# A change to a kernel

A Trainium2 kernel in raw Bass. Each change is traced through the code before it is run; then its result is given, and at the end why.

## The inputs

From the reference program:

~~~python
kernel_name = 'mk_macaron_d1_jaxref_r4_e17090'
_drawn_inputs = setup_inputs
def setup_inputs(seed: int=0):
    np.random.seed(seed)
    _w = jnp.asarray
    def _L0_attn_setup():
        import jax, jax.numpy as jnp
        import numpy as np
        H = 16
        def _alibi_slopes(n):
            start = 2.0 ** (-2.0 ** (-(np.log2(n) - 3)))
            return np.array([start * start ** i for i in range(n)], dtype=np.float32)
        key = jax.random.key(seed)
        ks = jax.random.split(key, 6)
        B, L, C = (2, 512, 256)
        scale = 0.02
        return {'q': jax.random.normal(ks[0], (B, L, C), dtype=jnp.float32), 'Wq': jax.random.normal(ks[1], (C, C), dtype=jnp.float32) * scale, 'Wk': jax.random.normal(ks[2], (C, C), dtype=jnp.float32) * scale, 'Wv': jax.random.normal(ks[3], (C, C), dtype=jnp.float32) * scale, 'Wo': jax.random.normal(ks[4], (C, C), dtype=jnp.float32) * scale, 'bo': jax.random.normal(ks[5], (C,), dtype=jnp.float32) * scale}
    _L0_attn_in = _L0_attn_setup()
    def _L0_ffn_setup():
        import jax, jax.numpy as jnp
        import numpy as np
        DIM = 256
        HIDDEN = 768
        SCALE = 1.0 / 127.0
        def _dequant(w_int, dtype):
            return w_int.astype(dtype) * jnp.asarray(SCALE, dtype)
        key = jax.random.key(seed)
        k_x, k_g, k_u, k_d = jax.random.split(key, 4)
        x = jax.random.normal(k_x, (4, 512, DIM), dtype=jnp.float32)
        w_gate = jax.random.randint(k_g, (HIDDEN, DIM), -127, 128, dtype=jnp.int32)
        w_up = jax.random.randint(k_u, (HIDDEN, DIM), -127, 128, dtype=jnp.int32)
        w_down = jax.random.randint(k_d, (DIM, HIDDEN), -127, 128, dtype=jnp.int32)
        return {'x': x, 'w_gate': w_gate, 'w_up': w_up, 'w_down': w_down}
    _L0_ffn_in = _L0_ffn_setup()
    _d = {'L0_attn_q': _L0_attn_in['q'], 'L0_attn_Wq': _L0_attn_in['Wq'], 'L0_attn_Wk': _L0_attn_in['Wk'], 'L0_attn_Wv': _L0_attn_in['Wv'], 'L0_attn_Wo': _L0_attn_in['Wo'], 'L0_attn_bo': _L0_attn_in['bo'], 'L0_ffn_w_gate': _L0_ffn_in['w_gate'], 'L0_ffn_w_up': _L0_ffn_in['w_up'], 'L0_ffn_w_down': _L0_ffn_in['w_down']}
    _x0 = _d['L0_attn_q']
    _d['L0_attn_q'] = jax.random.normal(jax.random.fold_in(jax.random.key(seed), 1), (8, 512, 256), dtype=_x0.dtype)
    del _x0
    return _d
def setup_inputs(seed=0):
    import zlib
    import numpy as np
    out = dict(_drawn_inputs(seed))
    spreads = {}
    factors = {'L0_attn_Wq': 35.652,
     'L0_attn_Wk': 35.332,
     'L0_attn_Wv': 34.73,
     'L0_attn_Wo': 34.803,
     'L0_attn_bo': 64.0}
    for name, (base, spread) in spreads.items():
        noise = np.random.default_rng([zlib.crc32(name.encode()), seed]).standard_normal(out[name].shape)
        drawn = base * np.exp(spread * noise) if base else spread * noise
        out[name] = jnp.asarray(drawn.astype(out[name].dtype))
    for name, factor in factors.items():
        out[name] = (out[name] * factor).astype(out[name].dtype)
    return out
~~~

## The kernel

This version passes the check below. Parts that the changes do not touch are left out, as marked.

~~~python
from contextlib import ExitStack
import numpy as np
import concourse.bass as bass
from concourse import mybir
F32 = mybir.dt.float32
F32R = mybir.dt.float32r
I32 = mybir.dt.int32
ALU = mybir.AluOpType
ACT = mybir.ActivationFunctionType
P = 128
B, L, C = 8, 512, 256
H, D = 16, 16
FF = 768
TT = L // P
KC = C // P
FT = FF // P
QH = 4
NQ = H // QH
STEPS = 2 * TT
LEAD = 12
SEG = 64
NSEG = L // SEG
ROW_BIAS = 4 * D
ROW_MAX = ROW_BIAS + 4 * NSEG
ROWS = ROW_MAX + 2
DEQ = float(np.float32(1.0 / 127.0))
EPS = 1e-5
MAGIC = float(0x5F3759DF)
NEWTON = 3
LN_OPS = 4 + 4 + 3 + 3 * NEWTON
# ... lines 31 to 59 left out
FILLS = {
# ... lines 61 to 67 left out
ALL_FILLS = list(FILLS.values())
FILLS_BEFORE = ["qk0_next", "qk1_next", "qk2_next", "qk3_next", "v0_next", "v1_next", "max0_next"]
FIRST_FILLS = [f for f in ALL_FILLS if not f.endswith("_prev")]
LAST_FILLS = [f for f in ALL_FILLS if not f.endswith("_next") or f.startswith("xt")]
TAIL_FILLS = ["heads3_prev", "turn1_prev", "out0_prev", "out1_prev"]
def fill_no(b, name):
    if isinstance(b, int):
        if b < 0:
            return FILLS_BEFORE.index(name)
        if b == 0:
            return len(FILLS_BEFORE) + FIRST_FILLS.index(name)
        if b >= B - 1:
            until = len(FILLS_BEFORE) + len(FIRST_FILLS) + (B - 2) * len(ALL_FILLS)
            if b == B - 1:
                return until + LAST_FILLS.index(name)
            return until + len(LAST_FILLS) + TAIL_FILLS.index(name)
    return b * len(ALL_FILLS) + (
        len(FILLS_BEFORE) + len(FIRST_FILLS) - len(ALL_FILLS) + ALL_FILLS.index(name))
def build_program(nc, d_x, d_wgu, d_wdn, d_wqkv, d_wo, d_bo, d_qb, d_kb, d_diag, d_eye, d_out):
    d_parts = nc.dram_tensor("parts_scratch", (2, P, 2 * 2 * L), F32).ap()
    with ExitStack() as ctx:
        def sb(name, shape, dt=F32):
            return ctx.enter_context(nc.sbuf_tensor(name, shape, dt))
        def sem(name):
            return ctx.enter_context(nc.semaphore(name))
        x_sb = sb("x_sb", [P, B * TT * C])
        wgu = sb("wgu", [P, KC, 2 * FF])
        wdn = sb("wdn", [P, FT, C])
        wqkv = sb("wqkv", [P, KC, 3 * C])
        wo = sb("wo", [P, KC, C])
        bo = sb("bo", [P, C])
        eye = sb("eye", [P, P])
        diag = sb("diag", [P, H, P])
        q_aug = sb("q_aug", [P, H, L], F32R)
        k_aug = sb("k_aug", [P, H, L], F32R)
        v_aug = sb("v_aug", [P, TT, H, 2 * D])
        probs = sb("probs", [P, 2, QH, L])
        parts = sb("parts", [P, 2, 2, 2, L], F32R)
        xn = sb("xn", [P, TT, C])
        xnt = sb("xnt", [P, KC, L])
        v_new = sb("v_new", [P, TT, C])
        heads_t = sb("heads_t", [P, L])
        heads = sb("heads", [P, TT, C])
        att_t = sb("att_t", [P, KC, L])
        max_row = sb("max_row", [2 * QH, L], F32R)
        row_max = sb("row_max", [P, 2, TT, QH])
        max_in = sb("max_in", [P, TT, 2 * QH])
        den = sb("den", [P, TT, QH, 1])
        stats = sb("stats", [P, TT, 6])
        mean_var = sb("mean_var", [P, TT, 2])
        var = sb("var", [P, TT])
        rstd = sb("rstd", [P, TT])
        newton = sb("newton", [P, TT])
        flat = probs[:, :, :, :].rearrange("p a h q -> p (a h q)")
        hid = flat[:, 0:FT * L].rearrange("p (f q) -> p f q", f=FT)
        gated = flat[:, FT * L:(FT + 2) * L].rearrange("p (s q) -> p s q", s=2)
        ps = ctx.enter_context(nc.psum_tensor("ps", [P, 8, L], F32))
        scores_at, max_at, pv, misc = 0, 4, ps[:, 6, :], ps[:, 7, :]
        gate_at, up_at, turn_at, y_at = 0, 2, 4, 6
        misc_tiles = misc.rearrange("p (t c) -> p t c", t=2)
        x_in = [sem(f"x_loaded{b}") for b in range(B)]
        gu_in, dn_in, att_in, aug_in, stored = (sem(n) for n in ("gu_in", "dn_in", "att_in", "aug_in", "stored"))
        ln_step, xn_ready = sem("ln_step"), sem("xn_ready")
        ffn = [{n: sem(f"{n}_{w}") for n in ("turned", "xnt_ready", "gate_done", "up_done", "gated_ready",
                                             "hid_ready", "y_done", "y_used")} for w in ("a", "c")]
        ones_set, bo_added = sem("ones_set"), sem("bo_added")
        filled, drained, hi_ready = sem("filled"), sem("drained"), sem("hi_ready")
        s1_done, s1_used = sem("s1_done"), sem("s1_used")
        neg_hi, neg_ready = sem("neg_hi"), sem("neg_ready")
        aug_done = [sem(f"aug_done{n}") for n in range(2)]
        parts_out = sem("parts_out")
        max_moved = sem("max_moved")
        st_done, exp_done, fixed = sem("st_done"), sem("exp_done"), sem("fixed")
        pv_done, heads_t_ready, den_ready, v_ready = (sem(n) for n in ("pv_done", "heads_t_ready", "den_ready", "v_ready"))
        block = ctx.enter_context(nc.Block())
        def wait(eng, s, value):
            if not (isinstance(value, int) and value <= 0):
                eng.wait_ge(s, value)
        def turns(eng, body):
            body(0)
            with eng.Fori(1, B - 1) as b:
                body(b)
            body(B - 1)
        def first(b):
            return isinstance(b, int) and b == 0
        def last(b):
            return isinstance(b, int) and b == B - 1
# ... lines 155 to 159 left out
        def fill_parts(b, name):
            base = name.split("_")[0]
            seq = b + 1 if name.endswith("_next") else b - 1 if name.endswith("_prev") else b
            return seq, base[:-1], int(base[-1])
        @block.sync
        def _(sp):
            for b in range(B):
                sp.dma_start(x_sb[:, b * TT * C:(b + 1) * TT * C], d_x[b]).then_inc(x_in[b], 16)
                if b == 0:
                    sp.dma_start(eye[:], d_eye).then_inc(att_in, 16)
                if b == 1:
                    sp.dma_start(wqkv[:], d_wqkv.rearrange("(k p) n -> p k n", p=P)).then_inc(att_in, 16)
                    sp.dma_start(wo[:], d_wo.rearrange("(k p) n -> p k n", p=P)).then_inc(att_in, 16)
                    sp.dma_start(bo[:], d_bo.to_broadcast([P, C])).then_inc(att_in, 16)
            sp.dma_start(diag[:], d_diag).then_inc(att_in, 16)
            def put_parts(half):
                sp.dma_start(d_parts[half], parts[:, half, :, :, :].rearrange("p a b t -> p (a b t)").bitcast(F32)
                             ).then_inc(parts_out, 16)
            def get_rows(half, count):
                sp.wait_ge(parts_out, 16 * count)
                heads8 = slice(8 * half, 8 * half + 8)
                for rep in range(2):
                    for part in range(2):
                        for is_k, aug, r in ((0, q_aug, (2 * rep + part) * D), (1, k_aug, (2 * part + rep) * D)):
                            src = d_parts[half].rearrange("(h d) (a b t) -> d h a b t", d=D, a=2, b=2)
                            sp.dma_start(aug[r:r + D, heads8, :].bitcast(F32), src[:, :, is_k, part, :]
                                         ).then_inc(aug_done[half], 16)
            def move_max(quad, made):
                sp.wait_ge(drained, made + 1)
                for part in range(2):
                    sp.dma_start(q_aug[ROW_MAX + part:ROW_MAX + part + 1, quad * QH:(quad + 1) * QH, :].bitcast(F32),
                                 max_row[part * QH:(part + 1) * QH, :].bitcast(F32)).then_inc(max_moved, 16)
            for half in range(2):
                sp.wait_ge(drained, fill_no(-1, f"qk{2 * half + 1}_next") + 1)
                put_parts(half)
                get_rows(half, half + 1)
            move_max(0, fill_no(-1, "max0_next"))
            def turn(b):
                for n in range(NQ):
                    if n + 1 < NQ:
                        move_max(n + 1, fill_no(b, f"max{n + 1}"))
                    elif not last(b):
                        move_max(0, fill_no(b, "max0_next"))
                    if not last(b) and n == 1:
                        sp.wait_ge(st_done, b * (NQ * STEPS) + 2 * STEPS)
                        put_parts(0)
                        put_parts(1)
                        get_rows(0, 2 * b + 4)
                    if not last(b) and n == 3:
                        sp.wait_ge(st_done, b * (NQ * STEPS) + 4 * STEPS)
                        get_rows(1, 2 * b + 4)
            turns(sp, turn)
            def store(b):
                sp.wait_ge(ffn[1]["y_used"], 2 * b + 2)
                sp.dma_start(d_out[b], x_of(b, 0, TT)).then_inc(stored, 16)
            for b in range(B):
                store(b)
            sp.wait_ge(stored, 16 * B)
        @block.gpsimd
        def _(pool):
            pool.dma_start(wgu[:], d_wgu.rearrange("(k p) n -> p k n", p=P)).then_inc(gu_in, 16)
            pool.dma_start(wdn[:], d_wdn.rearrange("(k p) n -> p k n", p=P)).then_inc(dn_in, 16)
            pool.dma_start(q_aug[ROW_BIAS:ROW_MAX, :, :], d_qb).then_inc(aug_in, 16)
            pool.dma_start(k_aug[ROW_BIAS:ROWS, :, :],
                           d_kb.rearrange("r (o t) -> r o t", o=1).to_broadcast([ROWS - ROW_BIAS, H, L])
                           ).then_inc(aug_in, 16)
            nc.gpsimd.memset(v_aug[:], 1.0).then_inc(ones_set, 1)
            pool.wait_ge(ones_set, 1)
            def place_v(b, quad):
                nc.gpsimd.tensor_copy(
                    v_aug[:, :, quad * QH:(quad + 1) * QH, 0:D],
                    v_new[:, :, quad * QH * D:(quad + 1) * QH * D].rearrange("p t (g d) -> p t g d", g=QH),
                ).then_inc(v_ready, 1)
            pool.wait_ge(drained, fill_no(-1, "v1_next") + 1)
            for quad in range(3):
                place_v(0, quad)
            pool.wait_ge(att_in, 16 * 5)
            def add_bo(b):
                pool.wait_ge(xn_ready, TT * (B + b) + TT)
                for tile in range(TT):
# ... lines 240 to 265 left out
                            if (n, s) == (3, 4):
                                place_v(b + 1, 2)
            turns(pool, turn)
        @block.scalar
        def _(act):
            def ffn_turn(w, b):
                s = ffn[w]
                for f in range(FT):
                    act.wait_ge(s["gate_done"], FT * b + f + 1)
                    wait(act, s["hid_ready"], FT * b + f - 1)
                    nc.scalar.activation(gated[:, f % 2, :], ps[:, gate_at + f % 2, :], ACT.Silu, scale=DEQ
                                         ).then_inc(s["gated_ready"], 1)
                if not (w == 1 and last(b)):
                    turned(w, b + 1)
            def turned(w, b):
                s = ffn[w]
                act.wait_ge(s["turned"], 2 * b + 1 - 2 * w)
                nc.scalar.copy(xnt[:, 0, :], ps[:, turn_at, :]).then_inc(s["xnt_ready"], 1)
            turned(0, 0)
            turns(act, lambda b: ffn_turn(0, b))
            def drain(b, name):
                at = fill_no(b, name)
                seq, kind, part = fill_parts(b, name)
                if kind in ("heads", "out"):
                    return
                act.wait_ge(filled, at + 1)
                if kind == "xt":
                    nc.scalar.copy(xnt[:, part, :], misc).then_inc(drained, 1)
                elif kind == "qk":
                    half, is_k = part // 2, part % 2
                    if not (isinstance(seq, int) and seq == 0):
                        act.wait_ge(parts_out, 16 * 2 * seq)
                    nc.scalar.activation(parts[:, half, is_k, 0, :], misc, ACT.Copy,
                                         scale=1.0 if is_k else D ** -0.5).then_inc(hi_ready, 1)
                elif kind == "v":
                    if not (isinstance(seq, int) and seq == 0):
                        act.wait_ge(v_ready, NQ * seq)
                    nc.scalar.copy(v_new[:, 2 * part:2 * part + 2, :], misc_tiles).then_inc(drained, 1)
                elif kind == "max":
                    quad_no = seq * NQ + part
                    wait(act, max_moved, quad_no * (16 * 2))
                    nc.scalar.copy(max_row[:, :], misc[0:2 * QH, :]).then_inc(drained, 1)
                elif kind == "turn":
                    nc.scalar.copy(att_t[:, part, :], misc).then_inc(drained, 1)
            for name in FILLS_BEFORE:
                drain(-1, name)
            def take_heads(quad_no):
# ... lines 313 to 336 left out
        def _(dve):
# ... lines 338 to 366 left out
            def stats_ready(no):
                dve.wait_ge(ln_step, no * LN_OPS + TT)
            def turned(w, b):
                s = ffn[w]
                dve.wait_ge(s["turned"], 2 * b + 2 - 2 * w)
                nc.vector.tensor_copy(xnt[:, 1, :], ps[:, turn_at + 1, :]).then_inc(s["xnt_ready"], 1)
            def ffn_turn(w, b):
                s = ffn[w]
                then = (2 * w * B + b + 1, b + 1) if not last(b) else (B, 0) if w == 0 else None
                for f in range(FT):
                    dve.wait_ge(s["gated_ready"], FT * b + f + 1)
                    dve.wait_ge(s["up_done"], FT * b + f + 1)
                    if f == 0:
                        wait(dve, s["y_done"], 2 * b)
                    if then and f == 3:
                        stats_ready(then[0])
                        wait(dve, s["turned"], 2 * b + 2 - 2 * w)
                    nc.vector.scalar_tensor_tensor(hid[:, f, :], ps[:, up_at + f % 2, :], DEQ, gated[:, f % 2, :],
                                                   ALU.mult, ALU.mult).then_inc(s["hid_ready"], 1)
                    if then and f == 2:
                        if last(b):
# ... lines 388 to 400 left out
                ln_stats(0, 0, tile)
            stats_ready(0)
            ln_finish(0, 0)
            turned(0, 0)
            for b in range(1, B):
                dve.wait_ge(x_in[b], 16)
            turns(dve, lambda b: ffn_turn(0, b))
            dve.wait_ge(ffn[0]["y_used"], 2 * B)
# ... lines 409 to 423 left out
            def drain(b, name):
                at = fill_no(b, name)
                seq, kind, part = fill_parts(b, name)
                if kind == "qk":
                    half, is_k = part // 2, part % 2
                    dve.wait_ge(hi_ready, seq * 4 + part + 1)
                    nc.vector.scalar_tensor_tensor(parts[:, half, is_k, 1, :], misc, 1.0 if is_k else D ** -0.5,
                                                   parts[:, half, is_k, 0, :].bitcast(F32),
                                                   ALU.mult, ALU.subtract).then_inc(drained, 1)
                elif kind == "heads":
                    dve.wait_ge(filled, at + 1)
                    got = misc.rearrange("p (t g d) -> p t g d", t=TT, g=QH)
                    nc.vector.reciprocal(den[:, :, :, :], got[:, :, :, D:D + 1]).then_inc(den_ready, 1)
                    dve.wait_ge(den_ready, seq * NQ + part + 1)
                    nc.vector.tensor_tensor(
                        heads[:, :, part * QH * D:(part + 1) * QH * D].rearrange("p t (g d) -> p t g d", g=QH),
                        got[:, :, :, 0:D], den[:, :, :, :].to_broadcast([P, TT, QH, D]), ALU.mult
                    ).then_inc(drained, 1)
                elif kind == "out":
                    dve.wait_ge(filled, at + 1)
                    dve.wait_ge(bo_added, TT * (seq + 1))
                    xs = x_of(seq, 2 * part, 2)
                    nc.vector.tensor_tensor(xs, misc, xs, ALU.add).then_inc(drained, 1)
# ... lines 447 to 478 left out
        def _(pe):
            def matmul(out, lhs, rhs, start, stop, **k):
                return nc.tensor.matmul(out, lhs, rhs, start=start, stop=stop, **k)
            def turn_x(w, b):
                s = ffn[w]
                pe.wait_ge(xn_ready, TT * (2 * w * B + b + 1))
                if w == 1:
                    wait(pe, s["xnt_ready"], 2 * b - 2)
                else:
                    wait(pe, s["xnt_ready"], 2 * b)
                for k in range(KC):
                    for t in range(TT):
                        ins = nc.tensor.transpose(ps[:, turn_at + k, t * P:(t + 1) * P],
                                                  xn[:, t, k * P:(k + 1) * P], eye[:])
                    ins.then_inc(s["turned"], 1)
            def ffn_turn(w, b):
                s = ffn[w]
                if w == 0:
                    pe.wait_ge(s["xnt_ready"], 2 * b + 2)
                else:
                    wait(pe, s["xnt_ready"], 2 * b)
                for f in range(FT):
                    wait(pe, s["hid_ready"], FT * b + f - 1)
                    for which, at, done in ((0, gate_at, "gate_done"), (1, up_at, "up_done")):
                        for k in range(KC):
                            w0 = which * FF + f * P
                            ins = matmul(ps[:, at + f % 2, :], wgu[:, k, w0:w0 + P], xnt[:, k, :], k == 0, k == KC - 1)
                        ins.then_inc(s[done], 1)
                if not (w == 1 and last(b)):
                    turn_x(w, b + 1)
                wait(pe, s["y_used"], 2 * b)
                for f in range(FT):
                    pe.wait_ge(s["hid_ready"], FT * b + f + 1)
                    for t in range(TT):
                        out = ps[:, y_at + t // 2, (t % 2) * C:(t % 2 + 1) * C]
                        ins = matmul(out, hid[:, f, t * P:(t + 1) * P], wdn[:, f, :], f == 0 and t % 2 == 0,
                                     f == FT - 1, skip_group_check=True)
                        if f == FT - 1 and t % 2 == 1:
                            ins.then_inc(s["y_done"], 1)
            pe.wait_ge(att_in, 16 * 5)
            turn_x(0, 0)
            pe.wait_ge(gu_in, 16)
            pe.wait_ge(dn_in, 16)
            turns(pe, lambda b: ffn_turn(0, b))
            def fill(b, name):
                at = fill_no(b, name)
                seq, kind, part = fill_parts(b, name)
                wait(pe, drained, at)
# ... lines 527 to 529 left out
                        ins = nc.tensor.transpose(misc[:, t * P:(t + 1) * P], xn[:, t, part * P:(part + 1) * P], eye[:])
                elif kind == "qk":
                    w0 = (part % 2) * C + (part // 2) * P
                    for k in range(KC):
                        ins = matmul(misc, wqkv[:, k, w0:w0 + P], xnt[:, k, :], k == 0, k == KC - 1)
                elif kind == "v":
                    for t in range(2):
                        for k in range(KC):
                            tok = (2 * part + t) * P
                            ins = matmul(misc_tiles[:, t, :], xnt[:, k, tok:tok + P], wqkv[:, k, 2 * C:3 * C],
                                         k == 0, k == KC - 1)
                elif kind == "max":
                    pe.wait_ge(neg_ready, seq * NQ + part + 1)
                    for t in range(TT):
# ... lines 544 to 550 left out
                        ins = nc.tensor.transpose(misc[:, t * P:(t + 1) * P], heads[:, t, part * P:(part + 1) * P], eye[:])
                elif kind == "out":
                    for t in range(2):
                        for k in range(KC):
                            tok = (2 * part + t) * P
                            ins = matmul(misc_tiles[:, t, :], att_t[:, k, tok:tok + P], wo[:, k, :], k == 0, k == KC - 1)
                ins.then_inc(filled, 1)
            def scores_for_max(b, local):
                quad, u = (local // STEPS) % NQ, local % STEPS
                seq = b + local // (NQ * STEPS)
                h = quad * QH + u // 2
                if u == 0 and quad % 2 == 0:
                    pe.wait_ge(aug_done[quad // 2], (seq + 1) * (16 * 8))
                for i in range(2):
                    tile = 2 * (b * (NQ * STEPS) + local) + i
                    wait(pe, s1_used, tile - 1)
# ... lines 567 to 579 left out
            pe.wait_ge(ffn[0]["hid_ready"], FT * B)
            pe.wait_ge(ffn[0]["y_used"], 2 * B)
            pe.wait_ge(aug_in, 16 * 2)
            for name in FILLS_BEFORE[:-1]:
                fill(-1, name)
            for u in range(LEAD):
                scores_for_max(0, u)
# ... lines 587 to 617 left out
def kernel(**inputs):
    import concourse.bacc as bacc
    from concourse.bass_utils import run_bass_kernel_spmd
    def laid(a):
        return np.ascontiguousarray(a)
    x = np.asarray(inputs["L0_attn_q"])
    arrays = {
        "x_in": laid(x.reshape(B, TT, P, C).transpose(0, 2, 1, 3)).reshape(B, P, TT * C),
        "w_gate_up": laid(np.concatenate([np.asarray(inputs["L0_ffn_w_gate"]).T,
                                          np.asarray(inputs["L0_ffn_w_up"]).T], axis=1)),
        "w_down": laid(np.asarray(inputs["L0_ffn_w_down"]).T),
        "w_qkv": laid(np.concatenate([np.asarray(inputs[f"L0_attn_W{n}"]).T for n in "qkv"], axis=1)),
        "w_out": laid(np.asarray(inputs["L0_attn_Wo"]).T),
        "b_out": laid(np.asarray(inputs["L0_attn_bo"]).reshape(1, C)),
        **tables(),
    }
    nc = bacc.Bacc("TRN2", target_bir_lowering=False, num_devices=1)
    args = [nc.dram_tensor(n, a.shape, mybir.dt.from_np(a.dtype), kind="ExternalInput").ap() for n, a in arrays.items()]
    args.append(nc.dram_tensor("x_out", (B, P, TT * C), F32, kind="ExternalOutput").ap())
    build_program(nc, *args)
# ... lines 638 to 640 left out
~~~

## The check

Each version is built for the chip and then run in the instruction-level simulator with its race detector on. The run must end, and the outputs must be finite and agree with the reference within bounds. A version can fail by a data race, a semaphore race, a deadlock, NaN or inf, wrong values, a read of memory that it has not written, or a refusal by the build. The simulator fills memory that was never written with NaN and refuses most reads of bytes that still belong to an earlier tile.

## Change 1, to the kernel above

~~~diff
--- before.py
+++ after.py
@@ -24,6 +24,7 @@
 ROW_MAX = ROW_BIAS + 4 * NSEG
 ROWS = ROW_MAX + 2
 DEQ = float(np.float32(1.0 / 127.0))
+EXACT = 4096.0
 EPS = 1e-5
 MAGIC = float(0x5F3759DF)
 NEWTON = 3
@@ -83,33 +84,52 @@
             return until + len(LAST_FILLS) + TAIL_FILLS.index(name)
     return b * len(ALL_FILLS) + (
         len(FILLS_BEFORE) + len(FIRST_FILLS) - len(ALL_FILLS) + ALL_FILLS.index(name))
-def build_program(nc, d_x, d_wgu, d_wdn, d_wqkv, d_wo, d_bo, d_qb, d_kb, d_diag, d_eye, d_out):
+HI_KINDS = ("xt", "qk", "turn")
+def hi_no(b, name):
+    def of(fills):
+        return [f for f in fills if f.startswith(HI_KINDS)]
+    before, firsts, mids, lasts, tails = map(of, (FILLS_BEFORE, FIRST_FILLS, ALL_FILLS, LAST_FILLS, TAIL_FILLS))
+    if isinstance(b, int):
+        if b < 0:
+            return before.index(name)
+        if b == 0:
+            return len(before) + firsts.index(name)
+        if b >= B - 1:
+            until = len(before) + len(firsts) + (B - 2) * len(mids)
+            return until + (lasts.index(name) if b == B - 1 else len(lasts) + tails.index(name))
+    return b * len(mids) + (len(before) + len(firsts) - len(mids) + mids.index(name))
+def build_program(nc, d_x, d_wgu, d_wdn, d_watt, d_bo, d_qb, d_kb, d_diag, d_eye, d_out):
     d_parts = nc.dram_tensor("parts_scratch", (2, P, 2 * 2 * L), F32).ap()
     with ExitStack() as ctx:
-        def sb(name, shape, dt=F32):
-            return ctx.enter_context(nc.sbuf_tensor(name, shape, dt))
         def sem(name):
             return ctx.enter_context(nc.semaphore(name))
+        cursor = [-(-nc.sbuf_base // 32) * 32]
+        def sb(name, shape, dt=F32, at=None):
+            size = 4 * int(np.prod(shape[1:]))
+            offset = cursor[0] if at is None else at
+            if at is None:
+                cursor[0] += -(-size // 32) * 32
+            assert offset + size <= nc.sbuf_usable_end
+            return nc.alloc_sbuf_tensor_at(name, shape, dt, offset=offset)
+        def here():
+            return cursor[0]
         x_sb = sb("x_sb", [P, B * TT * C])
+        wgu_r = sb("wgu_r", [P, KC, 2 * FF], F32R, at=here())
         wgu = sb("wgu", [P, KC, 2 * FF])
+        wdn_r = sb("wdn_r", [P, FT, C], F32R, at=here())
         wdn = sb("wdn", [P, FT, C])
-        wqkv = sb("wqkv", [P, KC, 3 * C])
-        wo = sb("wo", [P, KC, C])
+        wqkv = sb("wqkv", [P, 2, KC, 3 * C], F32R)
+        wo = sb("wo", [P, 2, KC, C], F32R)
         bo = sb("bo", [P, C])
         eye = sb("eye", [P, P])
         diag = sb("diag", [P, H, P])
         q_aug = sb("q_aug", [P, H, L], F32R)
+        wgu_i = sb("wgu_i", [P, KC, 2 * FF], I32, at=here())
+        wdn_i = sb("wdn_i", [P, FT, C], I32, at=here() + 4 * KC * 2 * FF)
         k_aug = sb("k_aug", [P, H, L], F32R)
         v_aug = sb("v_aug", [P, TT, H, 2 * D])
-        probs = sb("probs", [P, 2, QH, L])
-        parts = sb("parts", [P, 2, 2, 2, L], F32R)
         xn = sb("xn", [P, TT, C])
-        xnt = sb("xnt", [P, KC, L])
-        v_new = sb("v_new", [P, TT, C])
-        heads_t = sb("heads_t", [P, L])
-        heads = sb("heads", [P, TT, C])
-        att_t = sb("att_t", [P, KC, L])
-        max_row = sb("max_row", [2 * QH, L], F32R)
+        xnt = sb("xnt", [P, 2, KC, L], F32R)
         row_max = sb("row_max", [P, 2, TT, QH])
         max_in = sb("max_in", [P, TT, 2 * QH])
         den = sb("den", [P, TT, QH, 1])
@@ -118,23 +138,39 @@
         var = sb("var", [P, TT])
         rstd = sb("rstd", [P, TT])
         newton = sb("newton", [P, TT])
-        flat = probs[:, :, :, :].rearrange("p a h q -> p (a h q)")
-        hid = flat[:, 0:FT * L].rearrange("p (f q) -> p f q", f=FT)
-        gated = flat[:, FT * L:(FT + 2) * L].rearrange("p (s q) -> p s q", s=2)
+        w_max = sb("w_max", [P, 3])
+        w_top = sb("w_top", [P, 1])
+        beyond = sb("beyond", [P, 1], I32)
+        own = here()
+        hid = sb("hid", [P, 2, L])
+        hid_r = sb("hid_r", [P, 2, FT, L], F32R)
+        gated = sb("gated", [P, 2, L])
+        w_att = sb("w_att", [P, KC, 4 * C])
+        cursor[0] = own
+        probs = sb("probs", [P, 2, QH, L])
+        parts = sb("parts", [P, 2, 2, 2, L], F32R)
+        v_new = sb("v_new", [P, TT, C])
+        heads_t = sb("heads_t", [P, L])
+        heads = sb("heads", [P, TT, C])
+        att_t = sb("att_t", [P, 2, KC, L], F32R)
+        max_row = sb("max_row", [2 * QH, L], F32R)
         ps = ctx.enter_context(nc.psum_tensor("ps", [P, 8, L], F32))
         scores_at, max_at, pv, misc = 0, 4, ps[:, 6, :], ps[:, 7, :]
         gate_at, up_at, turn_at, y_at = 0, 2, 4, 6
         misc_tiles = misc.rearrange("p (t c) -> p t c", t=2)
         x_in = [sem(f"x_loaded{b}") for b in range(B)]
-        gu_in, dn_in, att_in, aug_in, stored = (sem(n) for n in ("gu_in", "dn_in", "att_in", "aug_in", "stored"))
+        gu_in, dn_in, eye_in, watt_in, att_in, aug_in, stored = (
+            sem(n) for n in ("gu_in", "dn_in", "eye_in", "watt_in", "att_in", "aug_in", "stored"))
+        w_ready, w_seen, w_reduced, beyond_ready = (sem(n) for n in ("w_ready", "w_seen", "w_reduced", "beyond_ready"))
+        watt_hi, watt_ready, w_general = sem("watt_hi"), sem("watt_ready"), sem("w_general")
         ln_step, xn_ready = sem("ln_step"), sem("xn_ready")
         ffn = [{n: sem(f"{n}_{w}") for n in ("turned", "xnt_ready", "gate_done", "up_done", "gated_ready",
-                                             "hid_ready", "y_done", "y_used")} for w in ("a", "c")]
+                                             "hid_ready", "hid_hi", "hid_lo", "xnt_hi", "y_done", "y_used")} for w in ("a", "c")]
         ones_set, bo_added = sem("ones_set"), sem("bo_added")
         filled, drained, hi_ready = sem("filled"), sem("drained"), sem("hi_ready")
         s1_done, s1_used = sem("s1_done"), sem("s1_used")
         neg_hi, neg_ready = sem("neg_hi"), sem("neg_ready")
-        aug_done = [sem(f"aug_done{n}") for n in range(2)]
+        aug_done = [sem(f"aug_done{n}") for n in range(NQ)]
         parts_out = sem("parts_out")
         max_moved = sem("max_moved")
         st_done, exp_done, fixed = sem("st_done"), sem("exp_done"), sem("fixed")
@@ -163,27 +199,29 @@
             return seq, base[:-1], int(base[-1])
         @block.sync
         def _(sp):
-            for b in range(B):
+            sp.dma_start(x_sb[:, 0:TT * C], d_x[0]).then_inc(x_in[0], 16)
+            sp.dma_start(wgu_i[:], d_wgu.rearrange("(k p) n -> p k n", p=P)).then_inc(gu_in, 16)
+            sp.dma_start(eye[:], d_eye).then_inc(eye_in, 16)
+            sp.dma_start(wdn_i[:], d_wdn.rearrange("(k p) n -> p k n", p=P)).then_inc(dn_in, 16)
+            for b in range(1, B):
                 sp.dma_start(x_sb[:, b * TT * C:(b + 1) * TT * C], d_x[b]).then_inc(x_in[b], 16)
-                if b == 0:
-                    sp.dma_start(eye[:], d_eye).then_inc(att_in, 16)
                 if b == 1:
-                    sp.dma_start(wqkv[:], d_wqkv.rearrange("(k p) n -> p k n", p=P)).then_inc(att_in, 16)
-                    sp.dma_start(wo[:], d_wo.rearrange("(k p) n -> p k n", p=P)).then_inc(att_in, 16)
-                    sp.dma_start(bo[:], d_bo.to_broadcast([P, C])).then_inc(att_in, 16)
+                    sp.dma_start(w_att[:], d_watt.rearrange("(k p) n -> p k n", p=P)).then_inc(watt_in, 16)
+            sp.dma_start(bo[:], d_bo.to_broadcast([P, C])).then_inc(att_in, 16)
             sp.dma_start(diag[:], d_diag).then_inc(att_in, 16)
             def put_parts(half):
                 sp.dma_start(d_parts[half], parts[:, half, :, :, :].rearrange("p a b t -> p (a b t)").bitcast(F32)
                              ).then_inc(parts_out, 16)
-            def get_rows(half, count):
+            def get_rows(quad, count):
                 sp.wait_ge(parts_out, 16 * count)
-                heads8 = slice(8 * half, 8 * half + 8)
+                half = quad // 2
+                these = slice(QH * (quad % 2), QH * (quad % 2 + 1))
                 for rep in range(2):
                     for part in range(2):
                         for is_k, aug, r in ((0, q_aug, (2 * rep + part) * D), (1, k_aug, (2 * part + rep) * D)):
                             src = d_parts[half].rearrange("(h d) (a b t) -> d h a b t", d=D, a=2, b=2)
-                            sp.dma_start(aug[r:r + D, heads8, :].bitcast(F32), src[:, :, is_k, part, :]
-                                         ).then_inc(aug_done[half], 16)
+                            sp.dma_start(aug[r:r + D, quad * QH:(quad + 1) * QH, :].bitcast(F32),
+                                         src[:, these, is_k, part, :]).then_inc(aug_done[quad], 16)
             def move_max(quad, made):
                 sp.wait_ge(drained, made + 1)
                 for part in range(2):
@@ -192,7 +230,8 @@
             for half in range(2):
                 sp.wait_ge(drained, fill_no(-1, f"qk{2 * half + 1}_next") + 1)
                 put_parts(half)
-                get_rows(half, half + 1)
+                for quad in (2 * half, 2 * half + 1):
+                    get_rows(quad, half + 1)
             move_max(0, fill_no(-1, "max0_next"))
             def turn(b):
                 for n in range(NQ):
@@ -200,14 +239,12 @@
                         move_max(n + 1, fill_no(b, f"max{n + 1}"))
                     elif not last(b):
                         move_max(0, fill_no(b, "max0_next"))
-                    if not last(b) and n == 1:
-                        sp.wait_ge(st_done, b * (NQ * STEPS) + 2 * STEPS)
-                        put_parts(0)
-                        put_parts(1)
-                        get_rows(0, 2 * b + 4)
-                    if not last(b) and n == 3:
-                        sp.wait_ge(st_done, b * (NQ * STEPS) + 4 * STEPS)
-                        get_rows(1, 2 * b + 4)
+                    if not last(b):
+                        steps = STEPS + 4 if n == 0 else (n + 1) * STEPS
+                        sp.wait_ge(st_done, b * (NQ * STEPS) + steps)
+                        if n < 2:
+                            put_parts(n)
+                        get_rows(n, 2 * b + (3 if n == 0 else 4))
             turns(sp, turn)
             def store(b):
                 sp.wait_ge(ffn[1]["y_used"], 2 * b + 2)
@@ -217,14 +254,23 @@
             sp.wait_ge(stored, 16 * B)
         @block.gpsimd
         def _(pool):
-            pool.dma_start(wgu[:], d_wgu.rearrange("(k p) n -> p k n", p=P)).then_inc(gu_in, 16)
-            pool.dma_start(wdn[:], d_wdn.rearrange("(k p) n -> p k n", p=P)).then_inc(dn_in, 16)
+            pool.wait_ge(w_seen, 3)
+            nc.gpsimd.partition_all_reduce(w_top[:, :], w_max[:, 2:3], P, bass.bass_isa.ReduceOp.max).then_inc(w_reduced, 1)
+            pool.wait_ge(w_ready, 2)
+            pool.wait_ge(watt_ready, 1)
             pool.dma_start(q_aug[ROW_BIAS:ROW_MAX, :, :], d_qb).then_inc(aug_in, 16)
             pool.dma_start(k_aug[ROW_BIAS:ROWS, :, :],
                            d_kb.rearrange("r (o t) -> r o t", o=1).to_broadcast([ROWS - ROW_BIAS, H, L])
                            ).then_inc(aug_in, 16)
             nc.gpsimd.memset(v_aug[:], 1.0).then_inc(ones_set, 1)
             pool.wait_ge(ones_set, 1)
+            def split_hidden(w, b):
+                s = ffn[w]
+                for f in range(FT):
+                    pool.wait_ge(s["hid_hi"], FT * b + f + 1)
+                    nc.gpsimd.tensor_tensor(hid_r[:, 1, f, :], hid[:, f % 2, :], hid_r[:, 0, f, :].bitcast(F32),
+                                            ALU.subtract).then_inc(s["hid_lo"], 1)
+            turns(pool, lambda b: split_hidden(0, b))
             def place_v(b, quad):
                 nc.gpsimd.tensor_copy(
                     v_aug[:, :, quad * QH:(quad + 1) * QH, 0:D],
@@ -233,7 +279,7 @@
             pool.wait_ge(drained, fill_no(-1, "v1_next") + 1)
             for quad in range(3):
                 place_v(0, quad)
-            pool.wait_ge(att_in, 16 * 5)
+            pool.wait_ge(att_in, 16 * 2)
             def add_bo(b):
                 pool.wait_ge(xn_ready, TT * (B + b) + TT)
                 for tile in range(TT):
@@ -266,22 +312,37 @@
                             if (n, s) == (3, 4):
                                 place_v(b + 1, 2)
             turns(pool, turn)
+            turns(pool, lambda b: split_hidden(1, b))
         @block.scalar
         def _(act):
             def ffn_turn(w, b):
                 s = ffn[w]
+                def hidden_hi(f):
+                    act.wait_ge(s["hid_ready"], FT * b + f + 1)
+                    if f == 0:
+                        wait(act, s["y_done"], 2 * b)
+                    nc.scalar.copy(hid_r[:, 0, f, :], hid[:, f % 2, :]).then_inc(s["hid_hi"], 1)
                 for f in range(FT):
                     act.wait_ge(s["gate_done"], FT * b + f + 1)
                     wait(act, s["hid_ready"], FT * b + f - 1)
                     nc.scalar.activation(gated[:, f % 2, :], ps[:, gate_at + f % 2, :], ACT.Silu, scale=DEQ
                                          ).then_inc(s["gated_ready"], 1)
+                    if f >= 1:
+                        hidden_hi(f - 1)
+                hidden_hi(FT - 1)
                 if not (w == 1 and last(b)):
                     turned(w, b + 1)
             def turned(w, b):
                 s = ffn[w]
-                act.wait_ge(s["turned"], 2 * b + 1 - 2 * w)
-                nc.scalar.copy(xnt[:, 0, :], ps[:, turn_at, :]).then_inc(s["xnt_ready"], 1)
+                for k in range(KC):
+                    act.wait_ge(s["turned"], 2 * b + k + 1 - 2 * w)
+                    nc.scalar.copy(xnt[:, 0, k, :], ps[:, turn_at + k, :]).then_inc(s["xnt_hi"], 1)
+            act.wait_ge(dn_in, 16)
+            nc.scalar.copy(wdn_r[:], wdn_i[:]).then_inc(w_ready, 1)
             turned(0, 0)
+            act.wait_ge(watt_in, 16)
+            nc.scalar.copy(wqkv[:, 0, :, :], w_att[:, :, 0:3 * C]).then_inc(watt_hi, 1)
+            nc.scalar.copy(wo[:, 0, :, :], w_att[:, :, 3 * C:4 * C]).then_inc(watt_hi, 1)
             turns(act, lambda b: ffn_turn(0, b))
             def drain(b, name):
                 at = fill_no(b, name)
@@ -290,7 +351,7 @@
                     return
                 act.wait_ge(filled, at + 1)
                 if kind == "xt":
-                    nc.scalar.copy(xnt[:, part, :], misc).then_inc(drained, 1)
+                    nc.scalar.copy(xnt[:, 0, part, :], misc).then_inc(hi_ready, 1)
                 elif kind == "qk":
                     half, is_k = part // 2, part % 2
                     if not (isinstance(seq, int) and seq == 0):
@@ -306,7 +367,7 @@
                     wait(act, max_moved, quad_no * (16 * 2))
                     nc.scalar.copy(max_row[:, :], misc[0:2 * QH, :]).then_inc(drained, 1)
                 elif kind == "turn":
-                    nc.scalar.copy(att_t[:, part, :], misc).then_inc(drained, 1)
+                    nc.scalar.copy(att_t[:, 0, part, :], misc).then_inc(hi_ready, 1)
             for name in FILLS_BEFORE:
                 drain(-1, name)
             def take_heads(quad_no):
@@ -368,20 +429,21 @@
                 dve.wait_ge(ln_step, no * LN_OPS + TT)
             def turned(w, b):
                 s = ffn[w]
-                dve.wait_ge(s["turned"], 2 * b + 2 - 2 * w)
-                nc.vector.tensor_copy(xnt[:, 1, :], ps[:, turn_at + 1, :]).then_inc(s["xnt_ready"], 1)
+                for k in range(KC):
+                    dve.wait_ge(s["xnt_hi"], 2 * b + k + 1 - 2 * w)
+                    nc.vector.tensor_tensor(xnt[:, 1, k, :], ps[:, turn_at + k, :], xnt[:, 0, k, :].bitcast(F32),
+                                            ALU.subtract).then_inc(s["xnt_ready"], 1)
             def ffn_turn(w, b):
                 s = ffn[w]
                 then = (2 * w * B + b + 1, b + 1) if not last(b) else (B, 0) if w == 0 else None
                 for f in range(FT):
                     dve.wait_ge(s["gated_ready"], FT * b + f + 1)
                     dve.wait_ge(s["up_done"], FT * b + f + 1)
-                    if f == 0:
-                        wait(dve, s["y_done"], 2 * b)
+                    wait(dve, s["hid_lo"], FT * b + f - 1)
                     if then and f == 3:
                         stats_ready(then[0])
                         wait(dve, s["turned"], 2 * b + 2 - 2 * w)
-                    nc.vector.scalar_tensor_tensor(hid[:, f, :], ps[:, up_at + f % 2, :], DEQ, gated[:, f % 2, :],
+                    nc.vector.scalar_tensor_tensor(hid[:, f % 2, :], ps[:, up_at + f % 2, :], DEQ, gated[:, f % 2, :],
                                                    ALU.mult, ALU.mult).then_inc(s["hid_ready"], 1)
                     if then and f == 2:
                         if last(b):
@@ -401,7 +463,28 @@
                 ln_stats(0, 0, tile)
             stats_ready(0)
             ln_finish(0, 0)
+            dve.wait_ge(gu_in, 16)
+            nc.vector.tensor_copy(wgu_r[:], wgu_i[:]).then_inc(w_ready, 1)
+            nc.vector.tensor_reduce(w_max[:, 0:1], wgu_i[:].rearrange("p k n -> p (k n)"), mybir.AxisListType.X,
+                                    ALU.max, apply_absolute_value=True).then_inc(w_seen, 1)
+            dve.wait_ge(dn_in, 16)
+            nc.vector.tensor_reduce(w_max[:, 1:2], wdn_i[:].rearrange("p k n -> p (k n)"), mybir.AxisListType.X,
+                                    ALU.max, apply_absolute_value=True).then_inc(w_seen, 1)
+            dve.wait_ge(w_seen, 2)
+            nc.vector.tensor_tensor(w_max[:, 2:3], w_max[:, 0:1], w_max[:, 1:2], ALU.max).then_inc(w_seen, 1)
             turned(0, 0)
+            dve.wait_ge(w_reduced, 1)
+            nc.vector.tensor_scalar(beyond[:, :], w_top[:, :], EXACT, None, ALU.is_gt).then_inc(beyond_ready, 1)
+            dve.wait_ge(beyond_ready, 1)
+            with dve.If(dve.value_load(beyond[0:1, 0:1], min_val=0, max_val=1) != 0):
+                dve.wait_ge(w_ready, 2)
+                nc.vector.tensor_copy(wgu[:], wgu_i[:]).then_inc(w_general, 1)
+                nc.vector.tensor_copy(wdn[:], wdn_i[:]).then_inc(w_general, 1)
+            dve.wait_ge(watt_hi, 2)
+            nc.vector.tensor_tensor(wqkv[:, 1, :, :], w_att[:, :, 0:3 * C], wqkv[:, 0, :, :].bitcast(F32),
+                                    ALU.subtract).then_inc(watt_ready, 1)
+            nc.vector.tensor_tensor(wo[:, 1, :, :], w_att[:, :, 3 * C:4 * C], wo[:, 0, :, :].bitcast(F32),
+                                    ALU.subtract).then_inc(watt_ready, 1)
             for b in range(1, B):
                 dve.wait_ge(x_in[b], 16)
             turns(dve, lambda b: ffn_turn(0, b))
@@ -424,9 +507,14 @@
             def drain(b, name):
                 at = fill_no(b, name)
                 seq, kind, part = fill_parts(b, name)
-                if kind == "qk":
+                if kind in HI_KINDS:
+                    dve.wait_ge(hi_ready, hi_no(b, name) + 1)
+                if kind in ("xt", "turn"):
+                    to = xnt if kind == "xt" else att_t
+                    nc.vector.tensor_tensor(to[:, 1, part, :], misc, to[:, 0, part, :].bitcast(F32),
+                                            ALU.subtract).then_inc(drained, 1)
+                elif kind == "qk":
                     half, is_k = part // 2, part % 2
-                    dve.wait_ge(hi_ready, seq * 4 + part + 1)
                     nc.vector.scalar_tensor_tensor(parts[:, half, is_k, 1, :], misc, 1.0 if is_k else D ** -0.5,
                                                    parts[:, half, is_k, 0, :].bitcast(F32),
                                                    ALU.mult, ALU.subtract).then_inc(drained, 1)
@@ -497,29 +585,53 @@
                     pe.wait_ge(s["xnt_ready"], 2 * b + 2)
                 else:
                     wait(pe, s["xnt_ready"], 2 * b)
+                either(lambda weights, r: gate_up(weights[0], r, s, b))
+                if not (w == 1 and last(b)):
+                    turn_x(w, b + 1)
+                wait(pe, s["y_used"], 2 * b)
+                either(lambda weights, r: down(weights[1], r, s, b))
+            def either(products):
+                with pe.If(general != 0):
+                    pe.wait_ge(w_general, 2)
+                    products((wgu, wdn), F32)
+                with pe.Else():
+                    products((wgu_r, wdn_r), F32R)
+            def gate_up(weights, dtype, s, b):
                 for f in range(FT):
                     wait(pe, s["hid_ready"], FT * b + f - 1)
                     for which, at, done in ((0, gate_at, "gate_done"), (1, up_at, "up_done")):
+                        w0 = which * FF + f * P
                         for k in range(KC):
-                            w0 = which * FF + f * P
-                            ins = matmul(ps[:, at + f % 2, :], wgu[:, k, w0:w0 + P], xnt[:, k, :], k == 0, k == KC - 1)
+                            for part in range(2):
+                                moving = xnt[:, part, k, :]
+                                ins = matmul(ps[:, at + f % 2, :], weights[:, k, w0:w0 + P],
+                                             moving if dtype == F32R else moving.bitcast(F32),
+                                             k == 0 and part == 0, k == KC - 1 and part == 1)
                         ins.then_inc(s[done], 1)
-                if not (w == 1 and last(b)):
-                    turn_x(w, b + 1)
-                wait(pe, s["y_used"], 2 * b)
+            def down(weights, dtype, s, b):
                 for f in range(FT):
-                    pe.wait_ge(s["hid_ready"], FT * b + f + 1)
-                    for t in range(TT):
-                        out = ps[:, y_at + t // 2, (t % 2) * C:(t % 2 + 1) * C]
-                        ins = matmul(out, hid[:, f, t * P:(t + 1) * P], wdn[:, f, :], f == 0 and t % 2 == 0,
-                                     f == FT - 1, skip_group_check=True)
-                        if f == FT - 1 and t % 2 == 1:
-                            ins.then_inc(s["y_done"], 1)
-            pe.wait_ge(att_in, 16 * 5)
+                    for part in range(2):
+                        pe.wait_ge(s["hid_lo" if part else "hid_hi"], FT * b + f + 1)
+                        for t in range(TT):
+                            out = ps[:, y_at + t // 2, (t % 2) * C:(t % 2 + 1) * C]
+                            tokens = hid_r[:, part, f, t * P:(t + 1) * P]
+                            ins = matmul(out, tokens if dtype == F32R else tokens.bitcast(F32), weights[:, f, :],
+                                         f == 0 and part == 0 and t % 2 == 0, f == FT - 1 and part == 1,
+                                         skip_group_check=True)
+                            if f == FT - 1 and part == 1 and t % 2 == 1:
+                                ins.then_inc(s["y_done"], 1)
+            pe.wait_ge(eye_in, 16)
             turn_x(0, 0)
-            pe.wait_ge(gu_in, 16)
-            pe.wait_ge(dn_in, 16)
+            pe.wait_ge(w_ready, 2)
+            pe.wait_ge(beyond_ready, 1)
+            general = pe.value_load(beyond[0:1, 0:1], min_val=0, max_val=1)
             turns(pe, lambda b: ffn_turn(0, b))
+            def split_products(out, lhs, lhs_at, rhs, rhs_at):
+                made = [(k, a, c) for k in range(KC) for a, c in ((0, 0), (0, 1), (1, 0))]
+                for k, a, c in made:
+                    ins = matmul(out, lhs[:, a, k, lhs_at], rhs[:, c, k, rhs_at], (k, a, c) == made[0],
+                                 (k, a, c) == made[-1])
+                return ins
             def fill(b, name):
                 at = fill_no(b, name)
                 seq, kind, part = fill_parts(b, name)
@@ -530,14 +642,11 @@
                         ins = nc.tensor.transpose(misc[:, t * P:(t + 1) * P], xn[:, t, part * P:(part + 1) * P], eye[:])
                 elif kind == "qk":
                     w0 = (part % 2) * C + (part // 2) * P
-                    for k in range(KC):
-                        ins = matmul(misc, wqkv[:, k, w0:w0 + P], xnt[:, k, :], k == 0, k == KC - 1)
+                    ins = split_products(misc, wqkv, slice(w0, w0 + P), xnt, slice(0, L))
                 elif kind == "v":
                     for t in range(2):
-                        for k in range(KC):
-                            tok = (2 * part + t) * P
-                            ins = matmul(misc_tiles[:, t, :], xnt[:, k, tok:tok + P], wqkv[:, k, 2 * C:3 * C],
-                                         k == 0, k == KC - 1)
+                        tok = (2 * part + t) * P
+                        ins = split_products(misc_tiles[:, t, :], xnt, slice(tok, tok + P), wqkv, slice(2 * C, 3 * C))
                 elif kind == "max":
                     pe.wait_ge(neg_ready, seq * NQ + part + 1)
                     for t in range(TT):
@@ -551,16 +660,15 @@
                         ins = nc.tensor.transpose(misc[:, t * P:(t + 1) * P], heads[:, t, part * P:(part + 1) * P], eye[:])
                 elif kind == "out":
                     for t in range(2):
-                        for k in range(KC):
-                            tok = (2 * part + t) * P
-                            ins = matmul(misc_tiles[:, t, :], att_t[:, k, tok:tok + P], wo[:, k, :], k == 0, k == KC - 1)
+                        tok = (2 * part + t) * P
+                        ins = split_products(misc_tiles[:, t, :], att_t, slice(tok, tok + P), wo, slice(0, C))
                 ins.then_inc(filled, 1)
             def scores_for_max(b, local):
                 quad, u = (local // STEPS) % NQ, local % STEPS
                 seq = b + local // (NQ * STEPS)
                 h = quad * QH + u // 2
-                if u == 0 and quad % 2 == 0:
-                    pe.wait_ge(aug_done[quad // 2], (seq + 1) * (16 * 8))
+                if u == 0:
+                    pe.wait_ge(aug_done[quad], (seq + 1) * (16 * 8))
                 for i in range(2):
                     tile = 2 * (b * (NQ * STEPS) + local) + i
                     wait(pe, s1_used, tile - 1)
@@ -580,6 +688,7 @@
             pe.wait_ge(ffn[0]["hid_ready"], FT * B)
             pe.wait_ge(ffn[0]["y_used"], 2 * B)
             pe.wait_ge(aug_in, 16 * 2)
+            pe.wait_ge(watt_ready, 2)
             for name in FILLS_BEFORE[:-1]:
                 fill(-1, name)
             for u in range(LEAD):
@@ -626,12 +735,11 @@
         "w_gate_up": laid(np.concatenate([np.asarray(inputs["L0_ffn_w_gate"]).T,
                                           np.asarray(inputs["L0_ffn_w_up"]).T], axis=1)),
         "w_down": laid(np.asarray(inputs["L0_ffn_w_down"]).T),
-        "w_qkv": laid(np.concatenate([np.asarray(inputs[f"L0_attn_W{n}"]).T for n in "qkv"], axis=1)),
-        "w_out": laid(np.asarray(inputs["L0_attn_Wo"]).T),
+        "w_att": laid(np.concatenate([np.asarray(inputs[f"L0_attn_W{n}"]).T for n in "qkvo"], axis=1)),
         "b_out": laid(np.asarray(inputs["L0_attn_bo"]).reshape(1, C)),
         **tables(),
     }
-    nc = bacc.Bacc("TRN2", target_bir_lowering=False, num_devices=1)
+    nc = bacc.Bacc("TRN2", target_bir_lowering=False, num_devices=1, dynamic_dma_scratch_size=8192)
     args = [nc.dram_tensor(n, a.shape, mybir.dt.from_np(a.dtype), kind="ExternalInput").ap() for n, a in arrays.items()]
     args.append(nc.dram_tensor("x_out", (B, P, TT * C), F32, kind="ExternalOutput").ap())
     build_program(nc, *args)
~~~

### Trace

1. Hunks in order.
   - `EXACT` and `hi_no` are added. SBUF is placed by a `cursor`. `wgu_r`/`wdn_r` share bytes with `wgu`/`wdn`, `wgu_i`/`wdn_i` lie over `k_aug`, and `hid`, `hid_r`, `gated`, `w_att` lie over the attention buffers.
   - `wqkv`, `wo`, `xnt`, `att_t` gain a hi/lo dimension. `aug_done` grows to four, and new semaphores appear.
   - sync: integer weight loads, `get_rows` per quad, earlier `put_parts(0)`.
   - gpsimd: `partition_all_reduce`, `split_hidden`.
   - scalar: hi copies. vector: lo subtracts, weight maximum, `If`.
   - tensor: `either`, `gate_up`, `down`, `split_products`. Host: merged weights, DMA scratch 8192.

2. Space, in bytes per partition.
   - `x_sb` 32768, `wgu` 12288, `wdn` 6144, `wqkv` 12288, `wo` 4096, `bo` 1024, `eye` 512, `diag` 8192, `q_aug` 32768, `k_aug` 32768, `v_aug` 8192, `xn` 4096, `xnt` 8192: 163328.
   - The small tensors, rounded to 32, add 640: 163968.
   - From `own`: `probs` 16384, `parts` 16384, `v_new` 4096, `heads_t` 2048, `heads` 4096, `att_t` 8192, `max_row` 2048: 53248. Total 217216.
   - The Trainium skill's SBUF page gives 224 KiB active less the DMA scratch: 229376 - 8192 = 221184. That leaves 3968 for whatever lies below `nc.sbuf_base`. It fits unless that base is large.

3. Does any k_aug write hit `wgu_i` early? `wgu_i` takes 12288 and `wdn_i` 6144, 18432 < 32768, so both stay inside `k_aug`. The readers are the two conversions (`w_ready` 2) and two reduces (`w_seen`). Pool waits `w_seen` 3, `w_ready` 2 and `watt_ready` 1 before its k_aug DMA; the sync writes to k_aug follow qk fills, far later. The optional copies come before `watt_ready` in the vector stream and are skipped for weights of at most 127. Closed.

4. Overlay at `own`: `hid` 0-4096, `hid_r` to 28672, `gated` to 32768, `w_att` 32768-40960. `w_att` covers `v_new`, `heads_t` and part of `heads`. Its last reader increments `watt_ready` to 2, and the tensor engine waits for 2 before any fill, so `v_new` is written later. `parts` (16384-32768) is first written after `filled`, and the tensor engine has by then waited `hid_ready` 48 and `hid_lo` 48 in `down`; its own reads precede in program order. Going into phase c, `gated` is written after `gate_done`, behind the last probability matmuls and the `aug_done` waits that followed the DMAs out of `parts`. Closed.

5. Hidden ring, phase a.
   - Vector writes `hid[:, f % 2]` after `hid_lo >= 6b + f - 1`. For b=0, f=2 that is 1: pool finished f=0, and pool started only after `hid_hi` 1, so scalar finished too. For b=3, f=0: 17, covering entry 16 of the same slot parity. For b=7, f=5: 46, covering f=3.
   - `hid_r[:, 0, 0]` is rewritten after `y_done >= 2b`; pool's half follows `hid_hi`. `down` increments `y_done` only at f=5, part=1, t=1 and 3: two per turn.
   - Does this deadlock? Scalar does activation f, then `hidden_hi(f-1)`. `gate_up` f=5 needs `hid_ready` 4; vector f=3 needs `hid_lo` 2, thus `hid_hi` 2, issued after activation f=2. `hidden_hi(0)` of turn b needs `down(b-1)`, earlier in the tensor stream. No cycle in the printed lines.

6. Turn banks 4 and 5. Scalar copies bank 4+k, then vector reads it after `xnt_hi >= 2b + k + 1 - 2w`; scalar has moved to the other bank, so the PSUM collision rule of the Trainium skill's PSUM page is kept. `xnt_ready` still rises by two per turn, now from one engine. `turn_x(0,b)` waits `2b` before rewriting banks. For w=1, b=1: `turned` 1 and 2, `xnt_hi` 1 and 2; consistent.

7. `hi_ready` counts. Scalar adds one for each xt, qk, turn fill. Before the loop the qk indices are 0 to 3, so vector waits 1 to 4; b=0 starts at 4 with FIRST_FILLS filtered; middle turns advance by the filtered `mids`; the last uses `until` with `B - 2` middles. This matches `fill_no`. `misc` is read by scalar, then vector, and the next fill waits `drained`, now given by vector for xt and turn. Whether the vector turn calls `drain` for those names stands in lines left out; its old `drain` silently fell through on kinds it did not handle.

8. Per-quad rows. Each quad gets 8 DMAs, 128 counts, and `scores_for_max` waits `(seq+1)*128` at u=0.
   - WAR: rows of quad 0 are rewritten after `st_done` 32b+12 >= 8, quad 1 after 16, quad 2 after 24, quad 3 after 32.
   - Progress: with LEAD 12, quad 0 of b+1 is needed near step 20, while sync needs only step 12. Quad 3 is needed near step 44 and is released at 32.
   - `parts_out`: 2 at first; b=0 takes 3 after half 0, 4 after half 1; b=3 takes 9 and 10; b=6 takes 15 and 16. Half 1 is put only after 2b+3 is reached, so no two puts overlap on the count. DRAM half 0 is rewritten at (b+1)*32+12, after tensor passed `aug_done[1]`; half 1 at +16, when lead step 24 had passed `aug_done[3]`.
   - Are qk0_next and qk1_next drained before `put_parts(0)`? Sync waits only max1's drain and step 12. The fill table is left out, so this cannot be settled; the odd `STEPS + 4` fits a chosen point behind those fills.

9. `att_in` is now 32: bo and diag. Tensor no longer waits it, only `eye_in`. Its eye and weights are covered by `eye_in`, `w_ready` 2 and `watt_ready` 2. Pool waits 32 before `add_bo`. The user of `diag` is not printed; pool's wait for both loads suggests it is pool.

10. Products and operands. `split_products` makes 6 matmuls over hi*hi, hi*lo, lo*hi, with start and stop on the first and last; both operands are F32R. In `v` and `out` fills, the second tile's start clears bits only after the first tile is complete. In `down`, only f=0, part=0, even t starts; the odd half finds clear bits and overwrites, as the PSUM page describes. Weights of at most 127 are exact and activations carry a remainder, so precision holds. Pool's subtract and reduce touch SBUF only. Vector subtracts take one PSUM input.

11. Scalars. `w_max[:, 2:3]` follows `w_seen` 2; pool writes `w_top`, vector waits `w_reduced`; `beyond` is loaded by both engines after `beyond_ready`. The value is 0, so `Else` runs and `w_general` is never awaited. Whether the builder takes these `If`/`Else` forms cannot be told from the lines.

12. Forecast: no printed line yields a fault. The riskiest access is the earlier `put_parts(0)` read of `parts`, ordered by max1's `drained` wait and `st_done` 32b+12, with the fill table unseen; next is the hid ring, closed by `hid_lo`. The small space margin and the unseen vector `drain` calls remain as lesser risks. A pass is expected.

Verdict before the run: it passes the check (chance of passing: 73 in 100).

### Result

The version passed the check.

## Why change 1 passed

A near version read memory that it had not written, or went out of bounds:

~~~text
RuntimeError: Attempt to read data for sbuf tensor wgu_r_50 (id: 7) accessed memory that's potentially conflicting with
  - wgu_51 (line 113, 
~~~

From that version to this one:

~~~diff
--- before.py
+++ after.py
@@ -163,5 +163,5 @@
             sem(n) for n in ("gu_in", "dn_in", "eye_in", "watt_in", "att_in", "aug_in", "stored"))
         w_ready, w_seen, w_reduced, beyond_ready = (sem(n) for n in ("w_ready", "w_seen", "w_reduced", "beyond_ready"))
-        watt_hi, watt_ready = sem("watt_hi"), sem("watt_ready")
+        watt_hi, watt_ready, w_general = sem("watt_hi"), sem("watt_ready"), sem("w_general")
         ln_step, xn_ready = sem("ln_step"), sem("xn_ready")
         ffn = [{n: sem(f"{n}_{w}") for n in ("turned", "xnt_ready", "gate_done", "up_done", "gated_ready",
@@ -258,4 +258,5 @@
             nc.gpsimd.partition_all_reduce(w_top[:, :], w_max[:, 2:3], P, bass.bass_isa.ReduceOp.max).then_inc(w_reduced, 1)
             pool.wait_ge(w_ready, 2)
+            pool.wait_ge(watt_ready, 1)
             pool.dma_start(q_aug[ROW_BIAS:ROW_MAX, :, :], d_qb).then_inc(aug_in, 16)
             pool.dma_start(k_aug[ROW_BIAS:ROWS, :, :],
@@ -338,5 +339,5 @@
                     nc.scalar.copy(xnt[:, 0, k, :], ps[:, turn_at + k, :]).then_inc(s["xnt_hi"], 1)
             act.wait_ge(dn_in, 16)
-            nc.scalar.copy(wdn[:], wdn_i[:]).then_inc(w_ready, 1)
+            nc.scalar.copy(wdn_r[:], wdn_i[:]).then_inc(w_ready, 1)
             turned(0, 0)
             act.wait_ge(watt_in, 16)
@@ -464,5 +465,5 @@
             ln_finish(0, 0)
             dve.wait_ge(gu_in, 16)
-            nc.vector.tensor_copy(wgu[:], wgu_i[:]).then_inc(w_ready, 1)
+            nc.vector.tensor_copy(wgu_r[:], wgu_i[:]).then_inc(w_ready, 1)
             nc.vector.tensor_reduce(w_max[:, 0:1], wgu_i[:].rearrange("p k n -> p (k n)"), mybir.AxisListType.X,
                                     ALU.max, apply_absolute_value=True).then_inc(w_seen, 1)
@@ -475,4 +476,9 @@
             dve.wait_ge(w_reduced, 1)
             nc.vector.tensor_scalar(beyond[:, :], w_top[:, :], EXACT, None, ALU.is_gt).then_inc(beyond_ready, 1)
+            dve.wait_ge(beyond_ready, 1)
+            with dve.If(dve.value_load(beyond[0:1, 0:1], min_val=0, max_val=1) != 0):
+                dve.wait_ge(w_ready, 2)
+                nc.vector.tensor_copy(wgu[:], wgu_i[:]).then_inc(w_general, 1)
+                nc.vector.tensor_copy(wdn[:], wdn_i[:]).then_inc(w_general, 1)
             dve.wait_ge(watt_hi, 2)
             nc.vector.tensor_tensor(wqkv[:, 1, :, :], w_att[:, :, 0:3 * C], wqkv[:, 0, :, :].bitcast(F32),
@@ -587,4 +593,5 @@
             def either(products):
                 with pe.If(general != 0):
+                    pe.wait_ge(w_general, 2)
                     products((wgu, wdn), F32)
                 with pe.Else():
~~~

The easiest place to break was the pair of names on one set of bytes: `wgu_r` is placed with `at=here()` just before `wgu`, and `wdn_r` likewise before `wdn`. In this version the conversions write the names that the taken branch reads: `nc.vector.tensor_copy(wgu_r[:], wgu_i[:])` and `nc.scalar.copy(wdn_r[:], wdn_i[:])`, each adding one to `w_ready`. The tensor engine waits `w_ready` 2, and `Else` multiplies `(wgu_r, wdn_r)`.

The near version wrote `wgu[:]` and `wdn[:]` but still read the `_r` tensors in `Else`. Its message names that pair: a read of `wgu_r_50` conflicting with `wgu_51`. The rule comes from the message and the check: the simulator refuses most reads under one tensor of bytes written last under another.

The F32 branch now has its own writers, inside `dve.If`, and its own `pe.wait_ge(w_general, 2)`. Those late copies still read `wgu_i` and `wdn_i`, which lie over `k_aug`. `pool.wait_ge(watt_ready, 1)` keeps Pool's DMA into `k_aug` behind them, since the first `watt_ready` increment follows the `If` in the vector stream. With weights of at most 127, `beyond` is 0, so the F32 branch was not run.

On a chip. No chip run of this version is shown, and a pass in the simulator leaves that open.

The trace in hindsight. The forecast was right. No single step decided it. Step 1 notes that `wgu_r`/`wdn_r` share bytes with `wgu`/`wdn`, and step 11 finds that `Else` runs. But no step matches the conversions' written names to the names read, the point on which the near version failed; step 12 ranks `parts` and the hid ring as riskiest instead.

Step 10, "Vector subtracts take one PSUM input": false for the `wqkv` and `wo` subtracts, whose inputs `w_att` and the hi half are both SBUF, so zero. The byte total 217216 and the margin 3968 recount correctly.

Steps 7 and 8 rested on the left-out vector turn and fill table; step 9 guessed that Pool uses `diag`. The pass settles space, these doubts and the `If`/`Else` forms for the simulator.

To carry over. When a change places two tensors on the same bytes, check for each branch that the last write before a read used the very name read, and that copies inside a conditional still precede reuse of their source bytes.
